# Wider slot ring read in place for gates and return addresses, an extra completion part, and a rescheduled tail of the mixture-of-experts block

A Trainium2 kernel in raw Bass, reviewed for correctness before it was run.

## The reference

~~~python
import numpy as np
import jax
import jax.numpy as jnp
def _softmax(x, axis=-1):
    return jax.nn.softmax(x, axis=axis)
def _gelu(x):
    return jax.nn.gelu(x, approximate=True)
def _silu(x):
    return jax.nn.silu(x)
def _sigmoid(x):
    return jax.nn.sigmoid(x)
def _layernorm(x, axis=-1, eps=1e-05):
    m = jnp.mean(x, axis=axis, keepdims=True)
    v = jnp.var(x, axis=axis, keepdims=True)
    return (x - m) / jnp.sqrt(v + eps)
def _scatter_add(tgt, idx, src, axis=0):
    return tgt.at[idx].add(src)
def _segment_sum(src, seg, n):
    return jax.ops.segment_sum(src, seg, n)
kernel_name = 'mk_seq_postln_d1_jaxref_r8_83b021'
def setup_inputs(seed: int=0):
    np.random.seed(seed)
    _w = jnp.asarray
    def _L0_attn_setup():
        import jax, jax.numpy as jnp
        import numpy as np
        B, S, D = (4, 256, 128)
        def _xavier(key, shape):
            bound = float(np.sqrt(6.0 / (shape[0] + shape[1])))
            return jax.random.uniform(key, shape, dtype=jnp.float32, minval=-bound, maxval=bound)
        key = jax.random.key(seed)
        k0, k1, k2, k3 = jax.random.split(key, 4)
        return {'embeddings': jax.random.normal(k0, (B, S, D), dtype=jnp.float32), 'W_Q': _xavier(k1, (D, D)), 'W_K': _xavier(k2, (D, D)), 'W_V': _xavier(k3, (D, D))}
    _L0_attn_in = _L0_attn_setup()
    def _L0_ffn_setup():
        import jax, jax.numpy as jnp
        import numpy as np
        TOP_K = 2
        TEMP = 0.9
        EPS = 1e-05
        B, S, D, F, E = (2, 256, 128, 512, 8)
        def _moe_forward(x, gate_w, gate_b, w1, b1, w2, b2, ln_g, ln_b):
            logits = (x @ gate_w + gate_b) / TEMP
            topk_vals, topk_idx = jax.lax.top_k(logits, TOP_K)
            keep = jax.nn.one_hot(topk_idx, E, dtype=jnp.bool_).any(-2)
            masked = jnp.where(keep, logits, -jnp.inf)
            gate_probs = jax.nn.softmax(masked, axis=-1)
            h = jnp.einsum('bsd,edf->bsef', x, w1) + b1
            h = jax.nn.gelu(h, approximate=False)
            expert_out = jnp.einsum('bsef,efd->bsed', h, w2) + b2
            out = jnp.einsum('bse,bsed->bsd', gate_probs, expert_out)
            mu = out.mean(-1, keepdims=True)
            var = out.var(-1, keepdims=True)
            out = (out - mu) / jnp.sqrt(var + EPS) * ln_g + ln_b
            return out
        key = jax.random.key(seed)
        ks = jax.random.split(key, 4)
        scale_in = 1.0 / np.sqrt(D)
        scale_ff = 1.0 / np.sqrt(F)
        return {'x': jax.random.normal(ks[0], (B, S, D), jnp.float32), 'gate_w': jax.random.normal(ks[1], (D, E), jnp.float32) * scale_in, 'gate_b': jnp.zeros((E,), jnp.float32), 'w1': jax.random.normal(ks[2], (E, D, F), jnp.float32) * scale_in, 'b1': jnp.zeros((E, F), jnp.float32), 'w2': jax.random.normal(ks[3], (E, F, D), jnp.float32) * scale_ff, 'b2': jnp.zeros((E, D), jnp.float32), 'ln_g': jnp.ones((D,), jnp.float32), 'ln_b': jnp.zeros((D,), jnp.float32)}
    _L0_ffn_in = _L0_ffn_setup()
    _d = {'L0_attn_embeddings': _L0_attn_in['embeddings'], 'L0_attn_W_Q': _L0_attn_in['W_Q'], 'L0_attn_W_K': _L0_attn_in['W_K'], 'L0_attn_W_V': _L0_attn_in['W_V'], 'L0_ffn_gate_w': _L0_ffn_in['gate_w'], 'L0_ffn_gate_b': _L0_ffn_in['gate_b'], 'L0_ffn_w1': _L0_ffn_in['w1'], 'L0_ffn_b1': _L0_ffn_in['b1'], 'L0_ffn_w2': _L0_ffn_in['w2'], 'L0_ffn_b2': _L0_ffn_in['b2'], 'L0_ffn_ln_g': _L0_ffn_in['ln_g'], 'L0_ffn_ln_b': _L0_ffn_in['ln_b']}
    _x0 = _d['L0_attn_embeddings']
    _d['L0_attn_embeddings'] = jax.random.normal(jax.random.fold_in(jax.random.key(seed), 1), (8, 512, 128), dtype=_x0.dtype)
    del _x0
    return _d
def reference(L0_attn_embeddings, L0_attn_W_Q, L0_attn_W_K, L0_attn_W_V, L0_ffn_gate_w, L0_ffn_gate_b, L0_ffn_w1, L0_ffn_b1, L0_ffn_w2, L0_ffn_b2, L0_ffn_ln_g, L0_ffn_ln_b):
    def _L0_attn_ref(embeddings, W_Q, W_K, W_V):
        import jax, jax.numpy as jnp
        import numpy as np
        B, S, D = (4, 256, 128)
        def _xavier(key, shape):
            bound = float(np.sqrt(6.0 / (shape[0] + shape[1])))
            return jax.random.uniform(key, shape, dtype=jnp.float32, minval=-bound, maxval=bound)
        _, seq_len, d = embeddings.shape
        Q = embeddings @ W_Q
        K = embeddings @ W_K
        V = embeddings @ W_V
        scale = 1.0 / jnp.sqrt(jnp.float32(d))
        scores = jnp.einsum('bqd,bkd->bqk', Q, K) * scale
        causal = jnp.tril(jnp.ones((seq_len, seq_len), dtype=bool))
        scores = jnp.where(causal[None, :, :], scores, -jnp.inf)
        probs = jax.nn.softmax(scores, axis=-1)
        return jnp.einsum('bqk,bkd->bqd', probs, V)
    def _L0_ffn_ref(x, gate_w, gate_b, w1, b1, w2, b2, ln_g, ln_b):
        import jax, jax.numpy as jnp
        import numpy as np
        TOP_K = 2
        TEMP = 0.9
        EPS = 1e-05
        B, S, D, F, E = (2, 256, 128, 512, 8)
        def _moe_forward(x, gate_w, gate_b, w1, b1, w2, b2, ln_g, ln_b):
            logits = (x @ gate_w + gate_b) / TEMP
            topk_vals, topk_idx = jax.lax.top_k(logits, TOP_K)
            keep = jax.nn.one_hot(topk_idx, E, dtype=jnp.bool_).any(-2)
            masked = jnp.where(keep, logits, -jnp.inf)
            gate_probs = jax.nn.softmax(masked, axis=-1)
            h = jnp.einsum('bsd,edf->bsef', x, w1) + b1
            h = jax.nn.gelu(h, approximate=False)
            expert_out = jnp.einsum('bsef,efd->bsed', h, w2) + b2
            out = jnp.einsum('bse,bsed->bsd', gate_probs, expert_out)
            mu = out.mean(-1, keepdims=True)
            var = out.var(-1, keepdims=True)
            out = (out - mu) / jnp.sqrt(var + EPS) * ln_g + ln_b
            return out
        return _moe_forward(x, gate_w, gate_b, w1, b1, w2, b2, ln_g, ln_b)
    x = L0_attn_embeddings
    x = _layernorm(x + _L0_attn_ref(x, L0_attn_W_Q, L0_attn_W_K, L0_attn_W_V), axis=-1)
    x = _layernorm(x + _L0_ffn_ref(x, L0_ffn_gate_w, L0_ffn_gate_b, L0_ffn_w1, L0_ffn_b1, L0_ffn_w2, L0_ffn_b2, L0_ffn_ln_g, L0_ffn_ln_b), axis=-1)
    return x
_drawn_inputs = setup_inputs
def setup_inputs(seed=0):
    import zlib
    import numpy as np
    out = dict(_drawn_inputs(seed))
    spreads = {'L0_ffn_gate_b': (0.0, 0.1),
     'L0_ffn_b1': (0.0, 0.1),
     'L0_ffn_b2': (0.0, 0.1),
     'L0_ffn_ln_g': (1.0, 0.2),
     'L0_ffn_ln_b': (0.0, 0.1)}
    factors = {}
    for name, (base, spread) in spreads.items():
        noise = np.random.default_rng([zlib.crc32(name.encode()), seed]).standard_normal(out[name].shape)
        drawn = base * np.exp(spread * noise) if base else spread * noise
        out[name] = jnp.asarray(drawn.astype(out[name].dtype))
    for name, factor in factors.items():
        out[name] = (out[name] * factor).astype(out[name].dtype)
    return out
~~~

## The kernel before

This version passed the check below.

Parts that the change does not touch are left out, as marked.

~~~python
from contextlib import ExitStack
import concourse.bass as bass
from concourse import mybir
F32 = mybir.dt.float32
F16 = mybir.dt.float16
BF16 = mybir.dt.bfloat16
I32 = mybir.dt.int32
U32 = mybir.dt.uint32
U8 = mybir.dt.uint8
ALU = mybir.AluOpType
ACT = mybir.ActivationFunctionType
AX = mybir.AxisListType
P = 128
FIRST = 4
UNROLL = 8
LAG = 4
W1_LAG = 3
AHEAD = 3
W1_AHEAD = 2
TEMPERATURE = 0.9
EPS = 1e-5
BSCALE = 64.0
MASKED = -1e30
RSQRT_MAGIC = float(0x5F3759DF)
def moe_block(nc, emb, W_Q, W_K, W_V, gate_w, gate_b, w1, b1, w2, b2, ln_g, ln_b, out):
    B, S, D = emb.shape
    E, _, F = w1.shape
    TB = S // P
    NT = B * TB
    N = NT * P
    FC = F // P
    TOPK = 2
    SCALE = float(D) ** -0.5
    assert D == P and TB == 4 and E == 8
    HALF = TB // 2
    PARTS = (4 * 2, 6 * 2, 7 * 2, 7 * 2 + 1, 8 * 2)
    NP = len(PARTS)
    REGION = N + P
    SLOTS = REGION * E + (E - 1) * P
    J = N * TOPK // P + E - 1
    FULL = FIRST * TB * TOPK - (E - 1)
    WHOLE = [b * HALF * TOPK + E - 1 for b in PARTS]
    REST = J - FULL
    BODIES = -(-J // UNROLL)
    LAST = J - (BODIES - 1) * UNROLL
    BOUND = FULL // UNROLL
    PADS_IN = BOUND - 1
    BLOCKS = 2 * E - 1
    ROW = D + 2
    GATE, BACK = D, D + 1
    slots = nc.dram_tensor("slots", [SLOTS, ROW], F32, kind="Internal").ap()
    returned = nc.dram_tensor("returned", [TOPK * N + BLOCKS * P, D], F32, kind="Internal").ap()
    ctx = ExitStack()
    with ctx:
        def sb(name, shape, dt=F32):
            return ctx.enter_context(nc.sbuf_tensor(name, shape, dt))
        def sem(name):
            return ctx.enter_context(nc.semaphore(name))
# ... lines 59 to 77 left out
        OFF = [P * i * (i + 1) // 2 for i in range(TB + 1)]
# ... lines 79 to 126 left out
        LO = 32
        b1_rows = sb("b1_rows", [E * FC, P])
        b1_cols = sb("b1_cols", [P, E * FC])
        bias_f = sb("bias_f", [LO + E, D])
        bias_t = sb("bias_t", [LO + E, D], F16)
        bias = sb("bias", [P, D], F16)
        RING = 4
        w1_now = sb("w1_now", [P, UNROLL, F])
        slot_x = sb("slot_x", [P, UNROLL, ROW])
        slot_back = sb("slot_back", [P, J], U32)
        slot_gate = sb("slot_gate", [P, 2 * UNROLL])
        slot_xT = sb("slot_xT", [P, RING, P])
        h = sb("h", [P, RING, F])
        Y_RING = 16
        y = x[:, 0:Y_RING, :]
        EARLY = 4 * TB
        pair = sb("pair", [P, TOPK, NT, D])
        sum_stats = sb("sum_stats", [P, NT, 6])
        sum_moments = sb("sum_moments", [P, NT, 2])
        sum_var, sum_tmp = sb("sum_var", [P, NT]), sb("sum_tmp", [P, NT])
        sum_rstd, sum_shift = sb("sum_rstd", [P, NT]), sb("sum_shift", [P, NT])
        bank = [ctx.enter_context(nc.psum_tensor(f"bank{i}", [P, 512], F32)) for i in range(8)]
# ... lines 149 to 152 left out
        def psT(s):
            return ps_of_step[(s - AHEAD) % 4][:, 0:P]
        def psT_of(j, s):
            return A0[:, j * P:(j + 1) * P] if isinstance(j, int) and j < AHEAD else psT(s)
        def psY(s):
            return ps_of_step[(s + LAG) % 4][:, P:P + D]
        prefix_psum = A1[:, P:P + (TB + 1) * E]
# ... lines 160 to 184 left out
        dispatched = [sem(f"dispatched{g}") for g in range(2)]
        padded_out = sem("padded_out")
        emptied = sem("emptied")
        bias_loaded, bias_ready = sem("bias_loaded"), sem("bias_ready")
        b1_psum, b1_ready = sem("b1_psum"), sem("b1_ready")
        slot_loaded = [sem(f"slot_loaded{s}") for s in range(UNROLL)]
        slot_read = sem("slot_read")
        wait_held = sem("wait_held")
        w1_ready = sem("w1_ready")
        w1_loaded = [sem(f"w1_loaded{s}") for s in range(UNROLL)]
        first_psum, step_done = sem("first_psum"), sem("step_done")
        slotT_ready, h_ready, y_ready = sem("slotT_ready"), sem("h_ready"), sem("y_ready")
        y_returned = [sem(f"y_returned{s}") for s in range(Y_RING)]
        pair_loaded = [sem(f"pair_loaded{b}") for b in range(B + 1)]
        normed, res_ready = sem("normed"), sem("res_ready")
# ... lines 200 to 202 left out
        NCONST, FIRST_CONST = 13 + B, 4
        UNITS = 3
        UNIT = [(0, 1), (2,), (3,)]
        block = ctx.enter_context(nc.Block())
        def xn(t):
            return rows[:, 0, t, 0:D]
        def returns_to(end):
            return [16 * len(range(s, end, Y_RING)) for s in range(Y_RING)]
        LOAD_AT = {b: WHOLE[0] + 15 + b for b in range(4)} | {b: WHOLE[1] + 10 + b for b in (4, 5)}
        LN_B_AT = WHOLE[0] - 3
        FINAL_AT, FINAL_SHARE = WHOLE[0] + 7, 6
        NORM_FROM, NORM_AT, OUT_AT, ROOT_AT = 2 * TB, 55, 67, (52, 65)
        LAST_ACT = HALF // 2
        LAST_TILES = NT - HALF
        ROOTS = ((0, 4 * TB), (0, 6 * TB), (4 * TB, 6 * TB), (6 * TB, 7 * TB), (6 * TB, 7 * TB),
                 (7 * TB, LAST_TILES), (7 * TB, LAST_TILES), (LAST_TILES, NT), (LAST_TILES, NT))
        def root_tiles(r):
            return slice(*ROOTS[r])
        def tiles_of(b):
            return range(LAST_TILES, NT) if b == B else range(b * TB, LAST_TILES if b == B - 1 else (b + 1) * TB)
        @block.sync
        def _(sp):
# ... lines 225 to 227 left out
            def copy_rows(b):
                tiles = slice(b * TB, (b + 1) * TB)
                sp.wait_ge(xn_ready, b + 1)
                sp.dma_start(rows[:, 1, tiles, 0:D], rows[:, 0, tiles, 0:D]).then_inc(rows_copied[b], 16)
            def fill_pads(e, at):
                sp.dma_start(slots[bass.ds(at, P), :], empty[:, e, :]).then_inc(padded_out, 16)
            def pad_rows():
                sp.wait_ge(pads_known, 1)
# ... lines 236 to 244 left out
            def tile_experts(first, n):
                _, e = nc.values_load_multi_w_load_instructions(
                    expert_of[0:1, bass.ds(LAG + first, n)], engines=[mybir.EngineType.SP], min_val=0, max_val=E - 1,
                    skip_runtime_bounds_check_because="table_link() computes 0 .. E - 1")
                return e
            def load_w1(j, e):
                sp.wait_ge(step_done, j - UNROLL + 1)
                sp.dma_start(w1_now[:, j % UNROLL, :], w1[bass.ds(e, 1)].rearrange("a p f -> (a p) f")).then_inc(w1_loaded[j % UNROLL], 16)
            def load_slots(s, at):
                sp.dma_start(slot_x[:, s, :], slots[bass.ds(at, P), :]).then_inc(slot_loaded[s], 16)
            def load_pair(b):
                tiles, batch = tiles_of(b), min(b, B - 1)
                for k in range(TOPK):
                    back = returned[k * N + batch * S:k * N + (batch + 1) * S, :].rearrange("(p t) d -> p t d", p=P)
                    sp.dma_start(pair[:, k, tiles.start:tiles.stop, :],
                                 back[:, tiles.start - batch * TB:tiles.stop - batch * TB, :]).then_inc(pair_loaded[b], 16)
            def wait_whole(n):
                for r, done in enumerate(returns_to(WHOLE[n])):
                    sp.wait_ge(y_returned[r], done)
            sp.dma_start(wq[:], W_Q).then_inc(w_loaded, 16)
            sp.dma_start(wk[:], W_K).then_inc(w_loaded, 16)
# ... lines 266 to 281 left out
            sp.wait_ge(const_ready, NCONST)
            sp.dma_start(slots[REGION * E:SLOTS, :].rearrange("(j p) w -> p j w", p=P), empty[:, E:BLOCKS, :]).then_inc(emptied, 16)
            for b in range(B - 3):
                copy_rows(b)
            sp.wait_ge(numbers_ready, 1)
            first_rows = tile_rows(0, AHEAD + 1)
            sp.wait_ge(dispatched[0], 16 * TOPK * FIRST * TB)
            for s, at in enumerate(first_rows):
                load_slots(s, at)
# ... lines 291 to 299 left out
            def body(i):
                tiles = LAST if isinstance(i, int) and i == BODIES - 1 else UNROLL
                at = tile_rows(i * UNROLL, tiles)
                late = isinstance(i, int) and i >= BOUND
                first_w1 = max(i * UNROLL - W1_LAG, BOUND * UNROLL) if late else 0
                experts = tile_experts(first_w1, i * UNROLL + tiles - W1_LAG - first_w1) if late else []
                for s in range(tiles):
                    j = i * UNROLL + s
                    sp.wait_ge(slot_read, j - (UNROLL - 1))
                    sp.sem_inc(wait_held, 1)
                    if isinstance(i, int) and j == FULL:
                        sp.wait_ge(dispatched[1], 16 * TOPK * (B - FIRST) * TB)
                        sp.wait_ge(padded_out, 16 * E)
                        sp.wait_ge(emptied, 16)
                    load_slots(s, at[s])
                    if i == PADS_IN and s == tiles // 2 - 1:
                        pads = pad_rows()
                    if i == PADS_IN and s >= tiles // 2:
                        for e in (2 * s - tiles, 2 * s - tiles + 1):
                            fill_pads(e, pads[e])
                    if j == UNROLL + AHEAD + 2:
                        copy_rows(B - 1)
                    if late and j - W1_LAG >= BOUND * UNROLL:
                        load_w1(j - W1_LAG, experts[j - W1_LAG - first_w1])
                    for b, at_j in LOAD_AT.items():
                        if isinstance(i, int) and j == at_j:
                            if b in (0, FIRST):
                                wait_whole(0 if b < FIRST else 1)
                            load_pair(b)
            for i in range(1, BOUND):
                body(i)
            sp.wait_ge(numbers_ready, 2)
            for i in range(BOUND, BODIES):
                body(i)
            for k, e in enumerate(tile_experts(J - W1_LAG, W1_LAG)):
                load_w1(J - W1_LAG + k, e)
            wait_whole(2)
            load_pair(B - 2)
            wait_whole(3)
            load_pair(B - 1)
            wait_whole(4)
            load_pair(B)
            out_p = out.rearrange("b (t p) d -> p (b t) d", p=P)
            sp.wait_ge(res_ready, EARLY // 2)
            sp.dma_start(out_p[:, 0:EARLY, :], pair[:, 1, 0:EARLY, :]).then_inc(stored, 16)
            for b, parts in ((4, 1), (5, 1), (6, 1), (7, 1), (8, 2)):
                tiles = slice(tiles_of(b).start, tiles_of(b).stop)
# ... lines 347 to 350 left out
        def _(pe):
# ... lines 352 to 358 left out
            def project_g(b):
                pe.wait_ge(xT_ready, b + 1)
                nc.tensor.matmul(A0[:], mqk[:], xT[:], start=True, stop=True).then_inc(g_psum, 1)
            def project_v(b):
                pe.wait_ge(g_ready, b + 1)
# ... lines 364 to 425 left out
                                         start=False, stop=(t == TB - 1))
                m.then_inc(route_psum, 1)
            def transpose_slots(i, s):
                pe.wait_ge(slot_loaded[s], i * 16 + 16)
                if not isinstance(i, int) or i * UNROLL + s - AHEAD >= LAG + 4:
                    pe.wait_ge(y_ready, i * UNROLL + (s - AHEAD - LAG - 3))
                return nc.tensor.transpose(psT_of(i if not isinstance(i, int) else i * UNROLL + s, s), slot_x[:, s, 0:D], ident[:])
            def step(b):
                transpose_x(b + 1)
                transpose_probs(b, 0)
                transpose_probs(b, 1)
                project_g(b + 1)
                if b == 2:
# ... lines 439 to 451 left out
            def last_step():
# ... lines 453 to 467 left out
                pe.wait_ge(attn_read, B)
                pe.wait_ge(slotT_ready, AHEAD)
                transpose_slots(0, AHEAD).then_inc(first_psum, 1)
                transpose_slots(0, AHEAD + 1).then_inc(first_psum, 1)
# ... lines 472 to 478 left out
            nc.tensor.transpose(A1[:, 0:P], wq[:], ident[:])
            nc.tensor.transpose(A1[:, P:2 * P], wk[:], ident[:]).then_inc(wT_psum, 1)
            transpose_x(0)
            pe.wait_ge(wT_ready, 1)
            nc.tensor.matmul(A1[:, 2 * P:3 * P], wqkT[:, 0:P], wqkT[:, P:2 * P], start=True, stop=True).then_inc(m_psum, 1)
            stay_awake(1)
            pe.wait_ge(m_ready, 1)
# ... lines 486 to 490 left out
            pe.wait_ge(b1_loaded, 16)
            nc.tensor.transpose(A1[:, 0:E * FC], b1_rows[:], ident[0:E * FC, 0:E * FC]).then_inc(b1_psum, 1)
            def one_hot(e):
                return by_expert[:].bitcast(U8)[:, bass.ds(e[1], 2 * P)].bitcast(F16)
            def expand(i, s, late):
                pe.wait_ge(slotT_ready, i * UNROLL + (s + 1))
                if late:
                    pe.wait_ge(w1_loaded[s], (i - BOUND) * 16 + 16)
                else:
                    pe.wait_ge(w1_ready, i * UNROLL + (s + 1))
# ... lines 501 to 504 left out
                for c in range(FC):
                    o, cols = bank_[:, c * P:(c + 1) * P], slice(c * P, (c + 1) * P)
                    m = nc.tensor.matmul(o, w1_now[:, s, cols], slot_xT[:, s % RING, :], start=True, stop=True)
                m.then_inc(step_done, 1)
            def contract(j, s, e):
                pe.wait_ge(h_ready, j + 1)
                if not isinstance(j, int) or j > 3:
                    pe.wait_ge(y_ready, j - 3)
                o = psY(s)
                nc.tensor.matmul(o, one_hot(e), bias[:], start=True, stop=False)
# ... lines 515 to 517 left out
                return m
            def expert_numbers(first, n):
                _, e = nc.values_load_multi_w_load_instructions(expert_of[0:1, bass.ds(first, n)],
                                                                engines=[mybir.EngineType.PE], min_val=0, max_val=E - 1,
                                                                skip_runtime_bounds_check_because="table_link() computes 0 .. E - 1")
                return [(pe.snap(k * (4 * FC * D)), pe.snap(k * (2 * P))) for k in e]
            FIRST_EXPANDED = 2
            def body(i, first=False, late=False, last=False):
                tiles = LAST if last else UNROLL
                e = expert_numbers(i * UNROLL, tiles)
                for s in range(FIRST_EXPANDED if first else 0, tiles):
                    if s + AHEAD < tiles:
                        transpose_slots(i, s + AHEAD)
                    elif not last:
                        transpose_slots(i + 1, s + AHEAD - UNROLL)
                    if not first or s >= LAG:
                        contract(i * UNROLL + s - LAG, (s - LAG) % UNROLL, e[s])
                    if not first and s == 3:
                        pe.wait_ge(route_read, B)
                    expand(i, s, late)
                    if first and s == 4:
                        prefix_sums(B - 2)
                    if first and s == 6:
                        transpose_xn(B - 1)
                    if first and s == 7:
# ... lines 543 to 550 left out
            pe.wait_ge(numbers_ready, 1)
            last_step()
            body(0, first=True)
            for i in range(1, BOUND):
                body(i)
            pe.wait_ge(numbers_ready, 2)
            with pe.Fori(BOUND, BODIES - 1) as i:
                body(i, late=True)
            body(BODIES - 1, late=True, last=True)
            e = expert_numbers(J, LAG)
            for s in range(LAG):
                contract(J - LAG + s, (J - LAG + s) % UNROLL, e[s]).then_inc(step_done, 1)
        @block.scalar
        def _(act):
            def copy_g(b):
                act.wait_ge(g_psum, b + 1)
                nc.scalar.activation(gT[:], A0[:], ACT.Copy).then_inc(g_ready, 1)
            def copy_v(b):
                act.wait_ge(v_psum, b + 1)
                nc.scalar.activation(v[:].rearrange("p t d -> p (t d)"), A0[:], ACT.Copy).then_inc(v_ready, 1)
            def copy_xnT(b):
                act.wait_ge(xnT_psum, b + 1)
                nc.scalar.activation(xnT[:], A1[:], ACT.Copy).then_inc(xnT_ready, 1)
            def copy_probsT(b, u):
                act.wait_ge(pT_psum, b * UNITS + (u + 1))
                a, n = OFF[UNIT[u][0]], OFF[UNIT[u][-1] + 1] - OFF[UNIT[u][0]]
                nc.scalar.activation(probsT[:, a:a + n], (T0, T1, T0)[u][:, 0:n], ACT.Copy).then_inc(pT_ready, 1)
            def normalise_x(b):
                act.wait_ge(rstd_ready, b + 1)
                for t in range(TB):
                    m = nc.scalar.activation(xn(b * TB + t), z[:, t, :], ACT.Identity, bias=shift[:, t:t + 1], scale=rstd[:, t:t + 1])
                m.then_inc(xn_ready, 1)
            def exponentials(b):
                for u in range(UNITS):
                    act.wait_ge(negmax_ready, b * UNITS + (u + 1))
                    for i in UNIT[u]:
                        col = slice(b * TB + i, b * TB + i + 1)
# ... lines 588 to 590 left out
            def copy_xT(b):
                act.wait_ge(xT_psum, b + 1)
                nc.scalar.activation(xT[:], A0[:], ACT.Copy).then_inc(xT_ready, 1)
            def gate_tanh(b):
                tiles = slice(b * TB, (b + 1) * TB)
                act.wait_ge(gap_ready, b + 1)
                nc.scalar.activation(egap[:, tiles], gap[:, tiles], ACT.Tanh, scale=0.5 / TEMPERATURE).then_inc(egap_ready, 1)
            def step(b):
# ... lines 599 to 613 left out
            def last_step(e):
# ... lines 615 to 623 left out
                copy_xnT(b - 1)
            act.dma_start(x[:, 0:TB, :], emb[0].rearrange("(t p) d -> p t d", p=P)).then_inc(x_loaded[0], 16)
            act.wait_ge(ones_ready, 1)
            nc.scalar.activation(egap[:, 0:1], ones[:, 0:1], ACT.Exp)
            act.wait_ge(wT_psum, 1)
            nc.scalar.activation(wqkT[:], A1[:, 0:2 * P], ACT.Copy).then_inc(wT_ready, 1)
            copy_xT(0)
            act.wait_ge(m_psum, 1)
            nc.scalar.activation(mqk[:], A1[:, 2 * P:3 * P], ACT.Copy, scale=SCALE).then_inc(m_ready, 1)
            copy_g(0)
            copy_v(0)
            exponentials(0)
            for b in range(B - 1):
                step(b)
            def expert_numbers(first, n):
                _, e = nc.values_load_multi_w_load_instructions(expert_of[0:1, bass.ds(first, n)],
                                                                engines=[mybir.EngineType.Activation], min_val=0, max_val=E - 1,
                                                                skip_runtime_bounds_check_because="table_link() computes 0 .. E - 1")
                return e
            def take_w1(s, e):
                nc.scalar.activation(w1_now[:, s % UNROLL, :], w1_all[:, bass.ds(e, 1), :].rearrange("p a f -> p (a f)"),
                                     ACT.Copy).then_inc(w1_ready, 1)
            def gelu(j, s, first):
                act.wait_ge(step_done, j + 1)
                bank_ = psH_first[s] if isinstance(j, int) and j < UNROLL else psH[s % 4]
                for c in range(FC):
                    cols = slice(c * P, (c + 1) * P)
                    m = nc.scalar.activation(h[:, s % RING, cols], bank_[:, cols], ACT.Gelu,
                                             bias=b1_cols[:, c:][:, bass.ds(first, 1)])
                m.then_inc(h_ready, 1)
            def scale_and_shift(k):
# ... lines 655 to 659 left out
            def take_root(r):
                act.wait_ge(aggregated, r + 1)
                tiles = root_tiles(r)
                nc.scalar.activation(sum_var[:, tiles].rearrange("p (t a) -> p t a", a=1), sum_moments[:, tiles, 1:2],
                                     ACT.Sqrt, bias=eps[:]).then_inc(rooted, 1)
            def normalise_late(b, r, done, n=TB):
                act.wait_ge(scaled, r + 1)
                for k in tiles_of(b)[0:n]:
                    m = scale_and_shift(k)
                m.then_inc(done, 1)
            def body(i, e=None, last=False):
                first = e is not None
                tiles = LAST if last else UNROLL
# ... lines 673 to 675 left out
                for s in range(tiles):
# ... lines 677 to 687 left out
                    if isinstance(i, int):
# ... lines 689 to 691 left out
                        if j in (NORM_AT, OUT_AT):
                            act.wait_ge(scaled, 1 if j == NORM_AT else 2)
                        t = NORM_FROM + 2 * (j - NORM_AT)
                        if NORM_FROM <= t < EARLY:
                            normalise(t, normed)
                        if j >= OUT_AT:
                            normalise(2 * (j - OUT_AT), res_ready)
            act.wait_ge(ew_loaded, 16 * 2 * E)
            act.wait_ge(b1_ready, 1)
            act.wait_ge(numbers_ready, 1)
            first_experts = expert_numbers(LAG, UNROLL + W1_AHEAD)
            last_step(first_experts)
            body(0, first_experts)
            for i in range(1, BODIES):
                if i == BOUND:
                    act.wait_ge(numbers_ready, 2)
                body(i, last=(i == BODIES - 1))
            take_root(2)
# ... lines 710 to 723 left out
        def _(dve):
# ... lines 725 to 758 left out
            def copy_slots(j, s):
                if isinstance(j, int) and j < AHEAD:
                    dve.wait_ge(first_psum, AHEAD)
                elif isinstance(j, int) and j < AHEAD + 2:
                    dve.wait_ge(first_psum, j + 1)
                else:
                    dve.wait_ge(step_done, j - (AHEAD - 1))
                vec.tensor_copy(slot_back[:, bass.ds(j, 1)], slot_x[:, s % UNROLL, BACK:ROW])
                vec.tensor_copy(slot_gate[:, j % (2 * UNROLL):j % (2 * UNROLL) + 1], slot_x[:, s % UNROLL, GATE:BACK]).then_inc(slot_read, 1)
                vec.tensor_copy(slot_xT[:, s % RING, :], psT_of(j, s)).then_inc(slotT_ready, 1)
            def norm_and_choose(b, norm=True, choose=True, route=None, table=False, slots=None):
                c = b - 1
                ctiles, buf = slice(c * TB, (c + 1) * TB), c % 2
                if norm:
                    dve.wait_ge(attn_read, b + 1)
# ... lines 774 to 827 left out
                if norm:
# ... lines 829 to 836 left out
                    vec.scalar_tensor_tensor(out=shift[:].rearrange("p (t a) -> p t a", a=1), in0=moments[:, :, 0:1], scalar=-1.0,
                                             in1=rstd[:].rearrange("p (t a) -> p t a", a=1), op0=ALU.mult, op1=ALU.mult).then_inc(rstd_ready, 1)
            ROUTE_LINKS = 4
            def route_link(b, q):
# ... lines 841 to 861 left out
                else:
                    vec.tensor_copy(slot_of[:, b, :], slot_f[:])
                    vec.tensor_scalar(rows[:, 1, tiles, GATE], egap[:, tiles], 0.5, 0.5, ALU.mult, ALU.add).then_inc(dispatch_ready, 1)
            ONE_EXPERT = 65536.0
            REST_AT = {UNROLL + 3: (0, 1, 2, 3), UNROLL + 4: (4, 5), UNROLL + 5: (6, 7), UNROLL + 6: (8,),
# ... lines 867 to 952 left out
            def split_biases():
                dve.wait_ge(bias_loaded, 32)
                low = slice(LO, LO + E)
                vec.tensor_scalar(bias_f[low, :], bias_f[low, :], BSCALE, None, ALU.mult).then_inc(bias_ready, 1)
                vec.tensor_scalar(bias[0:E, :], bias_f[0:E, :], BSCALE, None, ALU.mult).then_inc(bias_ready, 1)
                dve.wait_ge(bias_ready, 2)
                vec.tensor_copy(bias_t[low, :], bias_f[low, :]).then_inc(bias_ready, 1)
# ... lines 960 to 974 left out
            vec.tensor_copy(b1_cols[:], A1[:, 0:E * FC]).then_inc(b1_ready, 1)
            step(0)
            dve.wait_ge(gate_loaded, 32)
            for b in range(1, B):
                step(b)
            def weigh(i, s):
                dve.wait_ge(step_done, i * UNROLL + (s + LAG + 1))
                j = i * UNROLL + s
                if j >= Y_RING:
                    dve.wait_ge(y_returned[j % Y_RING], 16 * (j // Y_RING))
                vec.tensor_scalar(y[:, j % Y_RING, :], psY(s), slot_gate[:, j % (2 * UNROLL):j % (2 * UNROLL) + 1], None, ALU.mult).then_inc(y_ready, 1)
            one = "p (t a) -> p t a"
            def over(row, n):
                return row[:].rearrange("p (a d) -> p a d", a=1).broadcast_to([P, n, D])
            def minus_mean_times_rstd(tiles):
                return vec.scalar_tensor_tensor(out=sum_shift[:, tiles].rearrange(one, a=1), in0=sum_moments[:, tiles, 0:1],
                                                scalar=-1.0, in1=sum_rstd[:, tiles].rearrange(one, a=1),
                                                op0=ALU.mult, op1=ALU.mult)
            def add_pair(b):
                tiles = slice(tiles_of(b).start, tiles_of(b).stop)
                dve.wait_ge(pair_loaded[b], 16 * TOPK)
                vec.tensor_tensor(pair[:, 0, tiles, :], pair[:, 0, tiles, :], pair[:, 1, tiles, :], ALU.add)
            def take_stats(b):
# ... lines 998 to 1006 left out
            def plus_x(b):
                tiles = slice(b * TB, (b + 1) * TB)
                vec.tensor_tensor(pair[:, 0, tiles, :], pair[:, 1, tiles, :], rows[:, 0, tiles, 0:D], ALU.add)
            def finish_root(r, shifted=True):
                tiles = root_tiles(r)
                dve.wait_ge(rooted, r + 1)
# ... lines 1013 to 1028 left out
            HEAD = [("add", 3), ("stats", 4), ("aggregate", 2)]
            FUSED = [("centre", 5), ("rescale", 5), ("stats", 4), ("aggregate", 2)]
            PLAIN = [("scale", 3), ("plus", 3), ("stats", 4), ("aggregate", 2)]
            FINAL = [(what, b, cost) for b in range(4) for what, cost in HEAD]
            FINAL += [("centre", 0, 5), ("centre", 1, 5), ("root", 0, 3)]
            FINAL += [(what, b, cost) for b in (0, 1) for what, cost in FUSED[1:]]
            FINAL += [(what, b, cost) for b in (2, 3) for what, cost in PLAIN]
            FINAL += [(what, b, cost) for b in (4, 5) for what, cost in HEAD]
            FINAL += [("centre", 4, 5), ("centre", 5, 5), ("root", 1, 3)]
            FINAL += [(what, b, cost) for b in (4, 5) for what, cost in FUSED[1:]]
            def finished_by(j):
                share, n = FINAL_SHARE * (j - FINAL_AT), 0
                while n < len(FINAL) and sum(cost for _, _, cost in FINAL[:n + 1]) <= share:
                    n += 1
                return n
            def final_unit(q):
                what, b, _ = FINAL[q]
                again = (what, b) in [(w, c) for w, c, _ in FINAL[:q]]
                dve.drain()
                if what == "add":
                    add_pair(b)
                elif what == "stats":
                    take_stats(b)
                elif what == "aggregate":
                    m = aggregate(b)
                    if (b, again) in ((3, False), (5, False), (5, True)):
                        m.then_inc(aggregated, 1)
                elif what == "centre":
                    centre_times_g(b)
                elif what == "rescale":
                    times_rstd_plus_x(b)
                elif what == "scale":
# ... lines 1061 to 1063 left out
                else:
                    finish_root(b)
            def take_moments(b):
                dve.drain()
                take_stats(b)
                dve.drain()
                aggregate(b).then_inc(aggregated, 1)
            def last_steps():
                for q in range(finished_by(J), len(FINAL)):
                    final_unit(q)
                add_pair(6)
                take_moments(6)
                finish_root(2)
                centre_times_g(6)
                finish_root(3)
                dve.drain()
                times_rstd_plus_x(6)
                take_moments(6)
# ... lines 1082 to 1095 left out
                m.then_inc(late_ready[8], 1)
            def body(i, first=False, last=False):
                for s in range(LAST if last else UNROLL):
                    if (not last or s + AHEAD < LAST) and not (first and s < AHEAD):
# ... lines 1100 to 1115 left out
                    if j == LN_B_AT:
                        dve.wait_ge(small_loaded, 32)
                        dve.wait_ge(dispatched[0], 16 * TOPK * FIRST * TB)
                        dve.wait_ge(dispatched[1], 16 * TOPK * (B - FIRST) * TB)
                    if LN_B_AT <= j < LN_B_AT + B:
                        add_ln_b(j - LN_B_AT)
# ... lines 1122 to 1134 left out
        def _(pool):
            made = sem("made")
            g_ = nc.gpsimd
            g_.memset(ident[:], 0.0).then_inc(made, 1)
            g_.memset(mask[:], 0.0).then_inc(made, 1)
            pool.wait_ge(made, 2)
            g_.affine_select(out=ident[:], in_=ident[:], compare_op=ALU.not_equal, fill=1.0, base=0,
                             pattern=[[-1, P]], channel_multiplier=1).then_inc(const_ready, 1)
            g_.affine_select(out=mask[:], in_=mask[:], compare_op=ALU.is_ge, fill=MASKED, base=0,
                             pattern=[[-1, P]], channel_multiplier=1).then_inc(const_ready, 1)
            g_.memset(before[:], 1.0).then_inc(const_ready, 1)
            pool.wait_ge(const_ready, 3)
            g_.tensor_copy(ident_b[:], ident[:]).then_inc(const_ready, 1)
            g_.affine_select(out=before[:], in_=before[:], compare_op=ALU.is_gt, fill=0.0, base=0,
                             pattern=[[1, P]], channel_multiplier=-1).then_inc(const_ready, 1)
            g_.memset(ones_h[:], 1.0).then_inc(const_ready, 1)
            small = dict(channel_multiplier=0, allow_small_or_imprecise_dtypes=True)
            g_.iota(expert_id[:], [[1, E]], base=0, **small).then_inc(const_ready, 1)
            g_.iota(tile_start[:], [[P, REST]], base=0, **small).then_inc(const_ready, 1)
            g_.iota(first_place[:], [[REGION, E]], base=0, **small).then_inc(const_ready, 1)
            for b in range(B):
                g_.iota(rows[:, :, b * TB:(b + 1) * TB, BACK], [[N, TOPK], [1, TB]], base=b * S, channel_multiplier=TB,
                        allow_small_or_imprecise_dtypes=True).then_inc(const_ready, 1)
            g_.memset(expert_of[:], 0).then_inc(const_ready, 1)
            g_.memset(bias[:], 0.0).then_inc(const_ready, 1)
            g_.memset(empty[:], 0.0).then_inc(made, 1)
            g_.memset(by_expert[:], 0.0).then_inc(made, 1)
            pool.wait_ge(made, 4)
            g_.iota(empty[:, :, BACK], [[P, BLOCKS]], base=TOPK * N, channel_multiplier=1,
                    allow_small_or_imprecise_dtypes=True).then_inc(const_ready, 1)
            hot = by_expert[:].rearrange("p (e m) -> p e m", e=E)
            g_.affine_select(out=hot, in_=hot, compare_op=ALU.not_equal, fill=1.0 / BSCALE, base=0,
                             pattern=[[-1, E], [0, P]], channel_multiplier=1).then_inc(made, 1)
            pool.wait_ge(made, 5)
            g_.affine_select(out=hot, in_=hot, compare_op=ALU.not_equal, fill=1.0 / BSCALE, base=-LO,
                             pattern=[[-1, E], [0, P]], channel_multiplier=1).then_inc(const_ready, 1)
            RETURNS_AHEAD = 3
            def dispatch(b, t):
                for k in range(TOPK):
                    c = k * TB + t
                    g_.indirect_dma_start(slots, bass.IndirectOffsetOnAxis(ap=slot_of[:, b, c:c + 1], axis=0),
                                          rows[:, k, b * TB + t, :], None).then_inc(dispatched[0 if b < FIRST else 1], 16)
            def give_back(j):
                pool.wait_ge(y_ready, j + 1)
                g_.indirect_dma_start(returned, bass.IndirectOffsetOnAxis(ap=slot_back[:, j:j + 1], axis=0),
                                      y[:, j % Y_RING, :], None).then_inc(y_returned[j % Y_RING], 16)
            for b in range(B):
                if b == B - 1:
                    for j in range(RETURNS_AHEAD):
                        give_back(j)
                pool.wait_ge(dispatch_ready, b + 1)
# ... lines 1186 to 1190 left out
_INS = ["L0_attn_embeddings", "L0_attn_W_Q", "L0_attn_W_K", "L0_attn_W_V", "L0_ffn_gate_w", "L0_ffn_gate_b",
        "L0_ffn_w1", "L0_ffn_b1", "L0_ffn_w2", "L0_ffn_b2", "L0_ffn_ln_g", "L0_ffn_ln_b"]
def kernel(**inputs):
# ... lines 1194 to 1199 left out
    for name in _INS:
        a = _np.ascontiguousarray(inputs[name])
        arrays[f"in_{name}_dram"] = a
        args.append(nc.dram_tensor(f"in_{name}_dram", a.shape, _mybir.dt.from_np(a.dtype), kind="ExternalInput").ap())
    shape = arrays["in_L0_attn_embeddings_dram"].shape
    args.append(nc.dram_tensor("out_0_dram", shape, _mybir.dt.float32, kind="ExternalOutput").ap())
# ... lines 1206 to 1209 left out
~~~

## The change

The change drops the per-tile copies of the gate and return-address columns. `slot_x` becomes a ring of 24 tiles, so VectorE reads the gate, and the return scatter reads its row index, straight from the loaded slot. The return index is now written as int32 bits by `iota`. A fifth-batch completion part is added so the final normalisation of batches 4 to 6 can start earlier, and one of the trailing second matmuls moves ahead of the last expansion to shorten the tail.

~~~diff
--- before.py
+++ after.py
@@ -32,9 +32,9 @@
     TOPK = 2
     SCALE = float(D) ** -0.5
     assert D == P and TB == 4 and E == 8
     HALF = TB // 2
-    PARTS = (4 * 2, 6 * 2, 7 * 2, 7 * 2 + 1, 8 * 2)
+    PARTS = (4 * 2, 5 * 2, 6 * 2, 7 * 2, 7 * 2 + 1, 8 * 2)
     NP = len(PARTS)
     REGION = N + P
     SLOTS = REGION * E + (E - 1) * P
     J = N * TOPK // P + E - 1
@@ -131,11 +131,10 @@
         bias_t = sb("bias_t", [LO + E, D], F16)
         bias = sb("bias", [P, D], F16)
         RING = 4
         w1_now = sb("w1_now", [P, UNROLL, F])
-        slot_x = sb("slot_x", [P, UNROLL, ROW])
-        slot_back = sb("slot_back", [P, J], U32)
-        slot_gate = sb("slot_gate", [P, 2 * UNROLL])
+        SLOT_RING = 3 * UNROLL
+        slot_x = sb("slot_x", [P, SLOT_RING, ROW])
         slot_xT = sb("slot_xT", [P, RING, P])
         h = sb("h", [P, RING, F])
         Y_RING = 16
         y = x[:, 0:Y_RING, :]
@@ -187,9 +186,8 @@
         emptied = sem("emptied")
         bias_loaded, bias_ready = sem("bias_loaded"), sem("bias_ready")
         b1_psum, b1_ready = sem("b1_psum"), sem("b1_ready")
         slot_loaded = [sem(f"slot_loaded{s}") for s in range(UNROLL)]
-        slot_read = sem("slot_read")
         wait_held = sem("wait_held")
         w1_ready = sem("w1_ready")
         w1_loaded = [sem(f"w1_loaded{s}") for s in range(UNROLL)]
         first_psum, step_done = sem("first_psum"), sem("step_done")
@@ -207,12 +205,12 @@
         def xn(t):
             return rows[:, 0, t, 0:D]
         def returns_to(end):
             return [16 * len(range(s, end, Y_RING)) for s in range(Y_RING)]
-        LOAD_AT = {b: WHOLE[0] + 15 + b for b in range(4)} | {b: WHOLE[1] + 10 + b for b in (4, 5)}
+        LOAD_AT = {b: WHOLE[0] + 15 + b for b in range(4)} | {b: WHOLE[b - 3] + 14 for b in (4, 5)}
         LN_B_AT = WHOLE[0] - 3
-        FINAL_AT, FINAL_SHARE = WHOLE[0] + 7, 6
-        NORM_FROM, NORM_AT, OUT_AT, ROOT_AT = 2 * TB, 55, 67, (52, 65)
+        FINAL_AT, FINAL_SHARE = WHOLE[0] + 8, 7
+        NORM_FROM, NORM_AT, OUT_AT, ROOT_AT = 2 * TB, 55, 67, (52, 64)
         LAST_ACT = HALF // 2
         LAST_TILES = NT - HALF
         ROOTS = ((0, 4 * TB), (0, 6 * TB), (4 * TB, 6 * TB), (6 * TB, 7 * TB), (6 * TB, 7 * TB),
                  (7 * TB, LAST_TILES), (7 * TB, LAST_TILES), (LAST_TILES, NT), (LAST_TILES, NT))
@@ -250,9 +248,9 @@
             def load_w1(j, e):
                 sp.wait_ge(step_done, j - UNROLL + 1)
                 sp.dma_start(w1_now[:, j % UNROLL, :], w1[bass.ds(e, 1)].rearrange("a p f -> (a p) f")).then_inc(w1_loaded[j % UNROLL], 16)
             def load_slots(s, at):
-                sp.dma_start(slot_x[:, s, :], slots[bass.ds(at, P), :]).then_inc(slot_loaded[s], 16)
+                sp.dma_start(slot_x[:, s, :], slots[bass.ds(at, P), :]).then_inc(slot_loaded[s % UNROLL], 16)
             def load_pair(b):
                 tiles, batch = tiles_of(b), min(b, B - 1)
                 for k in range(TOPK):
                     back = returned[k * N + batch * S:k * N + (batch + 1) * S, :].rearrange("(p t) d -> p t d", p=P)
@@ -304,15 +302,17 @@
                 first_w1 = max(i * UNROLL - W1_LAG, BOUND * UNROLL) if late else 0
                 experts = tile_experts(first_w1, i * UNROLL + tiles - W1_LAG - first_w1) if late else []
                 for s in range(tiles):
                     j = i * UNROLL + s
-                    sp.wait_ge(slot_read, j - (UNROLL - 1))
+                    sp.wait_ge(slotT_ready, j - (UNROLL - 1))
                     sp.sem_inc(wait_held, 1)
+                    if j >= SLOT_RING:
+                        sp.wait_ge(y_returned[(j - SLOT_RING) % Y_RING], 16 * ((j - SLOT_RING) // Y_RING + 1))
                     if isinstance(i, int) and j == FULL:
                         sp.wait_ge(dispatched[1], 16 * TOPK * (B - FIRST) * TB)
                         sp.wait_ge(padded_out, 16 * E)
                         sp.wait_ge(emptied, 16)
-                    load_slots(s, at[s])
+                    load_slots(j % SLOT_RING, at[s])
                     if i == PADS_IN and s == tiles // 2 - 1:
                         pads = pad_rows()
                     if i == PADS_IN and s >= tiles // 2:
                         for e in (2 * s - tiles, 2 * s - tiles + 1):
@@ -322,23 +322,23 @@
                     if late and j - W1_LAG >= BOUND * UNROLL:
                         load_w1(j - W1_LAG, experts[j - W1_LAG - first_w1])
                     for b, at_j in LOAD_AT.items():
                         if isinstance(i, int) and j == at_j:
-                            if b in (0, FIRST):
-                                wait_whole(0 if b < FIRST else 1)
+                            if b == 0 or b >= FIRST:
+                                wait_whole(max(b - 3, 0))
                             load_pair(b)
             for i in range(1, BOUND):
                 body(i)
             sp.wait_ge(numbers_ready, 2)
             for i in range(BOUND, BODIES):
                 body(i)
             for k, e in enumerate(tile_experts(J - W1_LAG, W1_LAG)):
                 load_w1(J - W1_LAG + k, e)
-            wait_whole(2)
+            wait_whole(3)
             load_pair(B - 2)
-            wait_whole(3)
+            wait_whole(4)
             load_pair(B - 1)
-            wait_whole(4)
+            wait_whole(5)
             load_pair(B)
             out_p = out.rearrange("b (t p) d -> p (b t) d", p=P)
             sp.wait_ge(res_ready, EARLY // 2)
             sp.dma_start(out_p[:, 0:EARLY, :], pair[:, 1, 0:EARLY, :]).then_inc(stored, 16)
@@ -428,9 +428,9 @@
             def transpose_slots(i, s):
                 pe.wait_ge(slot_loaded[s], i * 16 + 16)
                 if not isinstance(i, int) or i * UNROLL + s - AHEAD >= LAG + 4:
                     pe.wait_ge(y_ready, i * UNROLL + (s - AHEAD - LAG - 3))
-                return nc.tensor.transpose(psT_of(i if not isinstance(i, int) else i * UNROLL + s, s), slot_x[:, s, 0:D], ident[:])
+                return nc.tensor.transpose(psT_of(i * UNROLL + s, s), slot_x[:, (i * UNROLL + s) % SLOT_RING, 0:D], ident[:])
             def step(b):
                 transpose_x(b + 1)
                 transpose_probs(b, 0)
                 transpose_probs(b, 1)
@@ -523,16 +523,18 @@
                 return [(pe.snap(k * (4 * FC * D)), pe.snap(k * (2 * P))) for k in e]
             FIRST_EXPANDED = 2
             def body(i, first=False, late=False, last=False):
                 tiles = LAST if last else UNROLL
-                e = expert_numbers(i * UNROLL, tiles)
+                e = expert_numbers(i * UNROLL, tiles + (1 if last else 0))
                 for s in range(FIRST_EXPANDED if first else 0, tiles):
                     if s + AHEAD < tiles:
                         transpose_slots(i, s + AHEAD)
                     elif not last:
                         transpose_slots(i + 1, s + AHEAD - UNROLL)
                     if not first or s >= LAG:
                         contract(i * UNROLL + s - LAG, (s - LAG) % UNROLL, e[s])
+                    if last and s == LAST - 1:
+                        contract(J - LAG, (J - LAG) % UNROLL, e[s + 1]).then_inc(step_done, 1)
                     if not first and s == 3:
                         pe.wait_ge(route_read, B)
                     expand(i, s, late)
                     if first and s == 4:
@@ -553,13 +555,13 @@
             body(0, first=True)
             for i in range(1, BOUND):
                 body(i)
             pe.wait_ge(numbers_ready, 2)
-            with pe.Fori(BOUND, BODIES - 1) as i:
+            for i in range(BOUND, BODIES - 1):
                 body(i, late=True)
             body(BODIES - 1, late=True, last=True)
             e = expert_numbers(J, LAG)
-            for s in range(LAG):
+            for s in range(1, LAG):
                 contract(J - LAG + s, (J - LAG + s) % UNROLL, e[s]).then_inc(step_done, 1)
         @block.scalar
         def _(act):
             def copy_g(b):
@@ -643,9 +645,9 @@
             def take_w1(s, e):
                 nc.scalar.activation(w1_now[:, s % UNROLL, :], w1_all[:, bass.ds(e, 1), :].rearrange("p a f -> p (a f)"),
                                      ACT.Copy).then_inc(w1_ready, 1)
             def gelu(j, s, first):
-                act.wait_ge(step_done, j + 1)
+                act.wait_ge(step_done, j + 1 + (1 if isinstance(j, int) and j == J - 1 else 0))
                 bank_ = psH_first[s] if isinstance(j, int) and j < UNROLL else psH[s % 4]
                 for c in range(FC):
                     cols = slice(c * P, (c + 1) * P)
                     m = nc.scalar.activation(h[:, s % RING, cols], bank_[:, cols], ACT.Gelu,
@@ -762,10 +764,8 @@
                 elif isinstance(j, int) and j < AHEAD + 2:
                     dve.wait_ge(first_psum, j + 1)
                 else:
                     dve.wait_ge(step_done, j - (AHEAD - 1))
-                vec.tensor_copy(slot_back[:, bass.ds(j, 1)], slot_x[:, s % UNROLL, BACK:ROW])
-                vec.tensor_copy(slot_gate[:, j % (2 * UNROLL):j % (2 * UNROLL) + 1], slot_x[:, s % UNROLL, GATE:BACK]).then_inc(slot_read, 1)
                 vec.tensor_copy(slot_xT[:, s % RING, :], psT_of(j, s)).then_inc(slotT_ready, 1)
             def norm_and_choose(b, norm=True, choose=True, route=None, table=False, slots=None):
                 c = b - 1
                 ctiles, buf = slice(c * TB, (c + 1) * TB), c % 2
@@ -977,13 +977,13 @@
             dve.wait_ge(gate_loaded, 32)
             for b in range(1, B):
                 step(b)
             def weigh(i, s):
-                dve.wait_ge(step_done, i * UNROLL + (s + LAG + 1))
                 j = i * UNROLL + s
+                dve.wait_ge(step_done, j + LAG + (0 if j == J - LAG else 1))
                 if j >= Y_RING:
                     dve.wait_ge(y_returned[j % Y_RING], 16 * (j // Y_RING))
-                vec.tensor_scalar(y[:, j % Y_RING, :], psY(s), slot_gate[:, j % (2 * UNROLL):j % (2 * UNROLL) + 1], None, ALU.mult).then_inc(y_ready, 1)
+                vec.tensor_scalar(y[:, j % Y_RING, :], psY(s), slot_x[:, j % SLOT_RING, GATE:BACK], None, ALU.mult).then_inc(y_ready, 1)
             one = "p (t a) -> p t a"
             def over(row, n):
                 return row[:].rearrange("p (a d) -> p a d", a=1).broadcast_to([P, n, D])
             def minus_mean_times_rstd(tiles):
@@ -1031,12 +1031,14 @@
             PLAIN = [("scale", 3), ("plus", 3), ("stats", 4), ("aggregate", 2)]
             FINAL = [(what, b, cost) for b in range(4) for what, cost in HEAD]
             FINAL += [("centre", 0, 5), ("centre", 1, 5), ("root", 0, 3)]
             FINAL += [(what, b, cost) for b in (0, 1) for what, cost in FUSED[1:]]
-            FINAL += [(what, b, cost) for b in (2, 3) for what, cost in PLAIN]
-            FINAL += [(what, b, cost) for b in (4, 5) for what, cost in HEAD]
-            FINAL += [("centre", 4, 5), ("centre", 5, 5), ("root", 1, 3)]
+            FINAL += [(what, 2, cost) for what, cost in PLAIN]
+            FINAL += [(what, 4, cost) for what, cost in HEAD]
+            FINAL += [(what, 3, cost) for what, cost in PLAIN]
+            FINAL += [("centre", 4, 5)] + [(what, 5, cost) for what, cost in HEAD] + [("centre", 5, 5), ("root", 1, 3)]
             FINAL += [(what, b, cost) for b in (4, 5) for what, cost in FUSED[1:]]
+            FINAL += [(what, 6, cost) for what, cost in HEAD]
             def finished_by(j):
                 share, n = FINAL_SHARE * (j - FINAL_AT), 0
                 while n < len(FINAL) and sum(cost for _, _, cost in FINAL[:n + 1]) <= share:
                     n += 1
@@ -1050,9 +1052,9 @@
                 elif what == "stats":
                     take_stats(b)
                 elif what == "aggregate":
                     m = aggregate(b)
-                    if (b, again) in ((3, False), (5, False), (5, True)):
+                    if (b, again) in ((3, False), (5, False), (5, True), (6, False)):
                         m.then_inc(aggregated, 1)
                 elif what == "centre":
                     centre_times_g(b)
                 elif what == "rescale":
@@ -1070,10 +1072,8 @@
                 aggregate(b).then_inc(aggregated, 1)
             def last_steps():
                 for q in range(finished_by(J), len(FINAL)):
                     final_unit(q)
-                add_pair(6)
-                take_moments(6)
                 finish_root(2)
                 centre_times_g(6)
                 finish_root(3)
                 dve.drain()
@@ -1152,16 +1152,16 @@
             g_.iota(expert_id[:], [[1, E]], base=0, **small).then_inc(const_ready, 1)
             g_.iota(tile_start[:], [[P, REST]], base=0, **small).then_inc(const_ready, 1)
             g_.iota(first_place[:], [[REGION, E]], base=0, **small).then_inc(const_ready, 1)
             for b in range(B):
-                g_.iota(rows[:, :, b * TB:(b + 1) * TB, BACK], [[N, TOPK], [1, TB]], base=b * S, channel_multiplier=TB,
+                g_.iota(rows[:].bitcast(I32)[:, :, b * TB:(b + 1) * TB, BACK], [[N, TOPK], [1, TB]], base=b * S, channel_multiplier=TB,
                         allow_small_or_imprecise_dtypes=True).then_inc(const_ready, 1)
             g_.memset(expert_of[:], 0).then_inc(const_ready, 1)
             g_.memset(bias[:], 0.0).then_inc(const_ready, 1)
             g_.memset(empty[:], 0.0).then_inc(made, 1)
             g_.memset(by_expert[:], 0.0).then_inc(made, 1)
             pool.wait_ge(made, 4)
-            g_.iota(empty[:, :, BACK], [[P, BLOCKS]], base=TOPK * N, channel_multiplier=1,
+            g_.iota(empty[:].bitcast(I32)[:, :, BACK], [[P, BLOCKS]], base=TOPK * N, channel_multiplier=1,
                     allow_small_or_imprecise_dtypes=True).then_inc(const_ready, 1)
             hot = by_expert[:].rearrange("p (e m) -> p e m", e=E)
             g_.affine_select(out=hot, in_=hot, compare_op=ALU.not_equal, fill=1.0 / BSCALE, base=0,
                              pattern=[[-1, E], [0, P]], channel_multiplier=1).then_inc(made, 1)
@@ -1175,9 +1175,9 @@
                     g_.indirect_dma_start(slots, bass.IndirectOffsetOnAxis(ap=slot_of[:, b, c:c + 1], axis=0),
                                           rows[:, k, b * TB + t, :], None).then_inc(dispatched[0 if b < FIRST else 1], 16)
             def give_back(j):
                 pool.wait_ge(y_ready, j + 1)
-                g_.indirect_dma_start(returned, bass.IndirectOffsetOnAxis(ap=slot_back[:, j:j + 1], axis=0),
+                g_.indirect_dma_start(returned, bass.IndirectOffsetOnAxis(ap=slot_x[:, j % SLOT_RING, BACK:ROW].bitcast(U32), axis=0),
                                       y[:, j % Y_RING, :], None).then_inc(y_returned[j % Y_RING], 16)
             for b in range(B):
                 if b == B - 1:
                     for j in range(RETURNS_AHEAD):
~~~

## The check

The check is the build for the chip, then a run in the instruction-level simulator with its race detector on. The run must end, and the outputs must be finite and agree with the reference within bounds. The ways it can end:

A. it passes
B. a data race: two accesses to the same memory (SBUF, PSUM or DRAM) that nothing orders, a PSUM bank conflict among them
C. a semaphore race: a wait that different increments can meet, or an increment or clear that is not ordered with a wait and can change what the wait sees
D. deadlock or hang: instructions wait on each other for ever, whether the build finds the cycle, the simulator stops, or the run times out
E. NaN or inf turns up in an output or on the way
F. wrong values: finite, but they differ from the reference by more than the check allows
G. a read of memory that was never written or still holds another tile's data, or an access out of bounds
H. the build refuses the kernel: no space, an operand or instruction that the hardware rules do not allow, or a check of the builder such as low-precision accumulation
I. the chip stops the program with an error

## The review, before the run

Constants: J=71, BODIES=9, LAST=7, BOUND=3, FULL=25, WHOLE=[39,47,55,63,67,71], SLOT_RING=24.

**Slot ring reuse.** Load j overwrites tile j-24.
- The PE reader is covered by `sp.wait_ge(slotT_ready, j - (UNROLL - 1))`.
- The gate reader (`weigh`) and the scatter's index read are covered by the wait on `y_returned[(j - SLOT_RING) % Y_RING]` for `16 * ((j - SLOT_RING) // Y_RING + 1)`. That is exactly the completion of tile j-24's return.
- Tile j-8 shares this semaphore, but its `weigh` first waits for the earlier return, so the two increments never mix.
- Slack: tile j is needed at PE step j-3, and tile j-24 is weighed at step j-20. No cycle.

**`slot_loaded`.** There are still eight semaphores. Load j is issued only after tile j-8 was transposed, so one DMA is in flight per semaphore. `i * 16 + 16` remains right. DVE and Pool see the load through PE's wait, then `step_done`, then `y_ready`.

**Integer index.** `rows` and `empty` hold int32 bits in BACK. Dispatch, pads and slot loads are same-dtype DMAs. The transpose reads `0:D` and `weigh` reads `GATE:BACK`, so no arithmetic touches those bits. The largest index is 8192+14·128+127=10111, the last row of `returned`.

**Reordered contraction.** Expansions 0..69 give `step_done`=70, contract(67) gives 71, expand(70) 72, and contracts 68..70 give 73..75.
- gelu(70) waits 72, weigh(66) and weigh(67) wait 71, and weigh(68..70) wait 73..75. All match.
- The expert is `e[7]`=`expert_of[71]`, which is tile 67+LAG.
- h is safe: gelu(70) overwrites tile 66's buffer only after 72.

**PSUM for contract(67).** It writes `ps_of_step[3]` one step early. Earlier readers of that bank are copy_slots(70) and weigh(63), both in DVE step 67. PE has waited only for `slotT_ready`≥70 by then. The order therefore rests on `y_ready`≥64 and on copy_slots preceding weigh in the step. The visible start of the DVE body has the copy's condition first, so this holds.

**DVE blocking on pairs.** Cumulative FINAL cost against 7 per step gives these dependencies:

| unit | DVE step | SP load point | what SP needs |
|---|---|---|---|
| add 0 | 47 | j=54 | tile 38, weighed at step 42 |
| add 4 | 59 | j=61 | tile 46, step 50 |
| add 5 | 62 | j=69 | tile 54, step 58 |
| add 6 | 68 | after the loop | tile 62, step 66 |

Each requirement precedes the step that blocks.

**Roots.**
- `aggregated` reaches 1 at step 52, and root 0 at step 53 needs ACT's j=52.
- It reaches 2 at step 63. ACT takes root 1 at j=64, and DVE finishes it at step 64 after `step_done`≥65. No cycle.
- Root 1 covers tiles 0..23. Second statistics of batches 0..3 and first statistics of 4 and 5 all precede agg 5.
- Batch 6's first aggregate keeps its place as the fourth increment, as `take_moments(6)` did.
- ACT's OUT wait at j=67 needs `scaled`=2, set at step 64.

**Part indices.** Pairs 4, 5, 6, 7, 8 use WHOLE[1..5] = 5, 6, 7, 7.5, 8 batches. The bound 4·part+7 holds if the tile table sorts by every part.

**PE unroll.** Every `i` is now an integer. Bodies 1 and 2 already ran unrolled, and no body's expert load grows beyond eight.

**Least trust.** The table code that uses NP is not shown. If its links assumed five parts, or an added link came too late for `numbers_ready` 2, the result would be wrong data, a race on `returned` or a hang. NP is derived from `len(PARTS)`, which suggests generic code. SBUF is next: `slot_x` grows by 8320 bytes against 348 freed. The Trainium skill's SBUF page leaves about 208 KiB per partition, and the visible tensors plus a guess at the hidden ones come near 190 KiB.

A 78%, B 6%, C 2%, D 5%, E 1%, F 3%, G 1%, H 4%, I 0%.
Forecast: A

## The result

The version passed the check. It also gave the right result on a Trainium2 chip.

## Which parts matter

Each of these was run through the same check:

- the change without its part at lines 326 to 527 (from `if b in (0, FIRST):`) of the kernel before: was refused by the build ("IndexError: list index out of range /   line 1206, in kernel: moe_block(nc, *args) /   line 350, in moe_block: @block.tensor")

## Why

**Step count at the tail.** This is the densest place. Expansions 0 to 69 leave `step_done` at 70, the moved `contract(J - LAG, …)` makes it 71, expansion 70 makes it 72, and the last three contractions make 73 to 75.
- `gelu` of tile 70 waits `j + 1 + 1` = 72. With the old `j + 1`, contraction 67 would have met the wait before expansion 70 had written its bank (not run).
- `weigh` of tile 67 waits `j + LAG + 0` = 71, which contraction 67 itself supplies. `weigh` of tile 66 also waits 71; contraction 66 precedes contraction 67 in PE's order.

**Expert list.** The moved contraction takes `e[s + 1]` at s=6, so the last body needs eight numbers. `expert_numbers(i * UNROLL, tiles + (1 if last else 0))` reads them. The run with the part at lines 326 to 527 left out shows this need. That part holds this line, and without it the build stops in `@block.tensor` with "list index out of range". Seven numbers and index 7 explain that message. The build stopped there, so the run says nothing on the other edits in that part.

**PSUM bank of contraction 67.** It writes `ps_of_step[3]`, which `copy_slots` of tile 70 and `weigh` of tile 63 read. Before the change, contraction 67 came after expansion 70, hence after its wait on `slotT_ready`. Now `pe.wait_ge(y_ready, j - 3)` = 64 carries the order, and it covers the copy only because DVE issues that copy ahead of `weigh` of tile 63. The calls lie in omitted lines; the race detector's pass supports the order.

**Slot ring.** Load j overwrites tile j−24, which `weigh` and the scatter now read in place. `sp.wait_ge(y_returned[(j - SLOT_RING) % Y_RING], …)` counts that tile's return: j=24 needs 16 on semaphore 0, j=70 needs 48 on semaphore 14. The return follows `y_ready`, so both readers are finished. Without this wait, a load could overwrite an index still in use (not run). The gate would still be covered: load j waits until tile j−8 is transposed, and `transpose_slots` waits for `y_ready` of j−18 before that.

**Eight load semaphores for 24 slots.** `sp.wait_ge(slotT_ready, j - (UNROLL - 1))` holds load j until tile j−8 has been transposed and copied. Only one load per semaphore is therefore in flight, and `i * 16 + 16` stays exact.

**Return index.** Both `iota` calls write through `bitcast(I32)` and the scatter reads through `bitcast(U32)`. The deleted `slot_back` copy converted float to integer. Had one `iota` stayed float, the scatter would have taken a float's bits as a row number (not run).

**Pairs and parts.** `WHOLE` is now 39, 47, 55, 63, 67, 71. Batch 4 loads at 61 after `wait_whole(1)`, batch 5 at 69 after `wait_whole(2)`, and the tail uses 3, 4 and 5. The old tail numbers would have let batch 6 load after 55 tiles instead of 63 (not run).

**DVE blocking.** `last_steps` starts at `finished_by(J)`, so step j appears to run up to `finished_by(j + 1)`. On that reading the adds of batches 4, 5 and 6 fall in steps 59, 62 and 68. The tiles they need are weighed by steps 50, 58 and 66, so SP's wait does not depend on the blocked DVE step.

**Not settled.** The omitted table code for the sixth part, and the SBUF total, are known only through the pass. No single wait was removed and run.

## On a chip

The result states that this version also gave the right result on a Trainium2 chip, so the values are not left open for that run. Timing is: the moved contraction brings TensorE and VectorE closer together on one PSUM bank, and the Trainium skill's page "PSUM — Partial Sum Buffer" says the chip does not arbitrate such an overlap, so safety rests on the `y_ready` wait and on DVE issuing the copy of tile 70 ahead of `weigh` of tile 63.

## The review in hindsight

The forecast was right. The deciding step was counting `step_done` through the tail: "gelu(70) waits 72, weigh(66) and weigh(67) wait 71, and weigh(68..70) wait 73..75." It also identified `e[7]` as `expert_of[71]`; the run with a part left out failed the build with an index error that this index explains.

Two closings were softer than they read. "The visible start of the DVE body has the copy's condition first, so this holds" infers the order of calls from a condition whose body is omitted. The DVE step numbers rest on how `finished_by` is called, which only `last_steps` hints at. The review did mark the parts table and the SBUF total as guesses; the pass bears out the table and shows that the tensors fit.

## What to carry to other kernels

When one increment of a shared counting semaphore moves ahead of another, list every wait near the new place with its value and recheck which event meets it; also check any list that the moved call indexes, as the build refusal here shows. When private copies are dropped and a ring is read in place, check that the overwrite is ordered after every in-place reader, on each engine and queue. When a DMA ring is widened and its semaphores are not, and each transfer is waited for by its own count, check that another wait still keeps one transfer per semaphore in flight; the Trainium skill's page "DMA: Bandwidth & Descriptors" explains that with two in flight on one semaphore such a wait can pass before the earlier one has fully landed.
